# A change to a kernel

A Trainium2 kernel in raw Bass for eight cores. Each change is traced through the code before it is run; then its result is given, and at the end why.

## The inputs

From the reference program:

~~~python
kernel_name = 'mk_seq_postln_d2_jaxref_r8_f47f8d'
~~~

The reference program's inputs, by name, type and shape, before any split over the cores:

~~~text
L0_attn_x: float32 [4, 512, 256]
L0_attn_q_a_w: float32 [256, 192]
L0_attn_q_a_ln_w: float32 [192]
L0_attn_q_b_w: float32 [192, 3072]
L0_attn_kv_a_w: float32 [256, 128]
L0_attn_kv_a_ln_w: float32 [64]
L0_attn_kv_b_w: float32 [64, 4096]
L0_attn_o_w: float32 [2048, 256]
L0_ffn_gate_w: int32 [1024, 256]
L0_ffn_gate_scale: float32 [1024]
L0_ffn_up_w: int32 [1024, 256]
L0_ffn_up_scale: float32 [1024]
L0_ffn_down_w: int32 [256, 1024]
L0_ffn_down_scale: float32 [256]
L1_attn_w_qkv: float32 [256, 768]
L1_attn_w_out: float32 [256, 256]
L1_ffn_up_kernel: float32 [256, 1024]
L1_ffn_up_bias: float32 [1024]
L1_ffn_down_kernel: float32 [1024, 256]
L1_ffn_down_bias: float32 [256]
~~~

## The kernel

This version passes the check below. Parts that the changes do not touch are left out, as marked.

~~~python
from contextlib import ExitStack
import numpy as np
import concourse.bass as bass
from concourse import mybir
F32 = mybir.dt.float32
BF16 = mybir.dt.bfloat16
F32R = mybir.dt.float32r
U32 = mybir.dt.uint32
ALU = mybir.AluOpType
ACT = mybir.ActivationFunctionType
AX = mybir.AxisListType
P = 128
NCORES = 8
B, T, D = 4, 512, 256
SHARE = NCORES // B
TT = T // P
KD = D // P
H = 16
NP = H // 2
LN_EPS, RMS_EPS = 1e-5, 1e-6
NOPE, ROPE, VH, LAT, QL = 128, 64, 128, 64, 192
QH = NOPE + ROPE
QA = QL + LAT + ROPE
QREST = QL - P
SCALE0 = QH ** -0.5
STEPS = ((0, 1), (2,), (3,))
QOFF = (0, P, 0, 0)
PT_ROW = (TT - 1) * P
# ... lines 29 to 34 stand in the diff
KI = I // P
ZERO = 128.0
HD = D // H
OWN = P // SHARE
TO = T // SHARE
TOT = TO // P
HALF = T // 2
ROWS = 32
HG = P // ROWS
NG = H // HG
KEYS = tuple(2 * P * (t + 1) for t in range(TOT))
SPAN = tuple(TO - OWN * j for j in range(TT))
ST_AT = ((0, 0), (0, SPAN[0]), (1, 0), (1, SPAN[2]))
# ... lines 48 to 50 left out
PT_AT = (0, SPAN[0], SPAN[0] + SPAN[1], SPAN[0] + SPAN[1] + SPAN[2])
BS = 32
AMAX_PARTS = 4
BACK_PARTS = 4
NB = 2048 // BS
ROUND = 1.5 * 2.0 ** 22
FP4_MAX = 6.0
BUFS = 4
LAG0, LAG1 = 3, 4
NEG = -3.0e38
# ... lines 61 to 67 stand in the diff
C_ALL = C_HALF + 1
V_GATE, V_UP, V_BIAS, V_LNQ, V_ALL = 0, KI, 2 * KI, 3 * KI, 3 * KI + 2
R_DOWN, R_BIAS, R_LNKV, R_ALL = 0, D, 2 * D, 2 * D + LAT
class Chain:
    def __init__(self, engine, sem):
        self.engine, self.sem, self.n = engine, sem, 0
    def did(self, instruction):
        instruction.then_inc(self.sem, 1)
        self.n += 1
# ... lines 77 to 86 left out
class Prep:
    def __init__(self, sem):
        self.consts_loaded = sem("consts_loaded")
        self.bf_ready = sem("bf_ready")
# ... lines 91 to 99 left out
        self.wk_loaded = sem("wk_loaded")
        self.wv_loaded = sem("wv_loaded")
        self.wq_loaded = [sem(f"wq{g}_loaded") for g in range(GROUPS)]
        self.ow_loaded = [sem(f"ow{g}_loaded") for g in range(GROUPS)]
# ... lines 104 to 109 stand in the diff
        self.l1w_loaded = sem("l1w_loaded")
        self.lnq_scaled = sem("lnq_scaled")
        self.folded = sem("folded")
        self.fold_hi = sem("fold_hi")
        self.fold_lo = sem("fold_lo")
        self.rope_hi = sem("rope_hi")
        self.rope_lo = sem("rope_lo")
        self.wvo_out = sem("wvo_out")
        self.wvo_ready = sem("wvo_ready")
# ... lines 119 to 122 left out
        self.fp4_clipped = sem("fp4_clipped")
        self.fp4_rounded = sem("fp4_rounded")
        self.fp4_ready = sem("fp4_ready")
class Mla(Norm):
    def __init__(self, sem, stage):
# ... lines 128 to 135 left out
        self.lat_ready = sem(stage + "_lat_ready")
# ... lines 137 to 154 left out
        self.ctx_out = sem(stage + "_ctx_out")
# ... lines 156 to 199 left out
def build(nc, w, out):
    ctx = ExitStack()
    with ctx:
        def sb(name, shape, dt=F32):
            return ctx.enter_context(nc.sbuf_tensor(name, shape, dt))
        def sem(name):
            return ctx.enter_context(nc.semaphore(name))
        consts = sb("consts", [P, C_ALL])
        consts_bf = sb("consts_bf", [P, C_BF], BF16)
        zeros_bf = sb("zeros_bf", [P, 2 * P], BF16)
        params = sb("params", [P, V_ALL])
        prows = sb("prows", [P, R_ALL])
        eps = sb("eps", [P, 2])
        lnq_s = sb("lnq_s", [P, 2])
        x_tok = sb("x_tok", [P, TT, D])
        xT = sb("xT", [P, KD, T])
        res = sb("res", [P, TT, D])
        warm_bf = res[:, 0, :].bitcast(BF16)
        bn6 = sb("bn6", [P, TT, 6])
# ... lines 219 to 229 stand in the diff
        owncol_bf = consts_bf[:, C_OWNCOL:C_OWNCOL + OWN]
        sel = consts[:, C_SEL:C_SEL + OWN]
        selpad = consts[:, C_SELPAD:C_SELPAD + 2 * P].rearrange("p (a c) -> p a c", a=2)
        den_rows = consts[:, C_DEN:C_DEN + P]
        sign, half_scale = consts[:, C_SIGN:C_SIGN + 1], consts[:, C_HALF:C_HALF + 1]
        lnq = params[:, V_LNQ:V_LNQ + 2]
        down_scale = prows[:, R_DOWN:R_DOWN + D]
        down_bias = prows[:, R_BIAS:R_BIAS + D]
        lnkv = prows[:, R_LNKV:R_LNKV + LAT]
        eps_ln, eps_rms = eps[:, 0:1], eps[:, 1:2]
        arena = sb("arena", [P, 25988])
        arena_r = sb("arena_r", [P, 14336], F32R)
        def view(memory, at, dims):
            v = memory[:, at:at + int(np.prod(dims))]
            names = "abcd"[:len(dims)]
            if len(dims) == 1:
                return v
            return v.rearrange(f"p ({' '.join(names)}) -> p {' '.join(names)}", **dict(zip(names, dims)))
        class At:
            def __init__(self, memory, at=0):
                self.memory, self.at = memory, at
            def take(self, dims):
                v = view(self.memory, self.at, dims)
# ... lines 253 to 258 stand in the diff
        codes_at = r.at
        codes = [r.take([KD * I]) for _ in range(3)]
        wg, wu = (codes[m].rearrange("p (k i) -> p k i", k=KD) for m in range(2))
        wd = codes[2].rearrange("p (i d) -> p i d", i=KI)
        pT_at = At(arena)
        pT = [pT_at.take([(TT + 1) * PT_ROW]) for _ in range(2)]
        a.at = pT_at.at
        ctxT = a.take([NP, T])
        wvo = a.take([NP, D])
        fp4_at = a.at
        probs = [a.take([sum(PROBS)]) for _ in range(2)]
        ctab, stab = a.take([TT, ROPE]), a.take([TT, ROPE])
        crow, srow = a.take([T]), a.take([T])
        qkv = a.take([TT, QA])
        kaug = a.take([TT, 3 * LAT])
        kT = a.take([2, T])
        sq, qT = view(arena, a.at, [TT, QL + LAT]), a.take([2, T])
        krot, rot = view(arena, a.at, [2, TT, ROPE]), a.take([2, T])
        wqa = a.take([KD, QA])
        wkvT = a.take([2, H, LAT])
# ... lines 279 to 286 stand in the diff
        w4_up, w4_down = view(arena_r, 0, [KD, I]), view(arena_r, KD * I, [KI, D])
        q_at = r.at
        gate = f.take([BUFS, HALF])
        h_whole = f.take([BUFS, HALF])
        o = At(arena, fp4_at)
        offsets = [o.take([NB, BS]) for _ in range(2)]
        r = At(arena_r, codes_at)
        xoT = f.take([KD, TO])
        x_own = f.take([TOT, D])
        qA = r.take([NG, TO])
        kA, kB = r.take([NG, T]), r.take([NG, T])
        vaug = f.take([TT, H, ROWS])
        pT1 = [o.take([sum(SPAN)]) for _ in range(PT_BUFS)]
        nmax1 = f.take([2, TOT])
        diag = r.take([2, TO + OWN])
        ones = r.take([P])
        q_apart = view(arena_r, q_at, [H, TO])
        queries = view(arena_r, q_at, [H * TO + OWN])
        assert q_at + H * TO <= codes_at
        r = At(arena_r, q_at)
        x_parts1 = [r.take([KD, TO]) for _ in range(2)]
        h_parts1 = r.take([BUFS, 2, TO])
        ctx1 = f.take([NG, TO])
        ctx1n = f.take([NG, TO])
        inverse, inverse_rows = f.take([2, TOT * HG]), f.take([2, TOT * HG, ROWS])
        newton4 = f.take([4, TT])
        assert f.at <= fp4_at
        def w4_natural(m):
            return (w4_up, w4_down)[m].rearrange("p a b -> p (a b)")
        def probs_of(hh, q):
# ... lines 317 to 323 stand in the diff
        st_bank = ((bank[2], bank[3]), (bank[4], bank[5]))
        k_bank, q_bank, v_bank = ((bank[6], bank[4]), (bank[0], bank[7])), (bank[6], bank[4]), (bank[5], bank[6])
        def ctx1_of(i):
            return bank[6 + i % 2][:, 0:TO]
        def sums1_of(i):
            return bank[6 + i % 2][:, TO:TO + TOT * HG]
# ... lines 330 to 334 left out
        m1, f1, m2, f2 = Mla(sem, "mla"), Ffn(sem, "ffn0"), Mha(sem, "mha"), Ffn(sem, "ffn1")
        stored = sem("stored")
        block = ctx.enter_context(nc.Block())
        @block.sync
# ... lines 339 to 366 stand in the diff
            sp.wait_ge(stored, 16 * TOT)
        @block.gpsimd
        def _(pool):
            pool.memset(eps[:, 0:1], LN_EPS).then_inc(g.cleared, 1)
# ... lines 371 to 380 stand in the diff
                    pool.wait_ge(g.ints_loaded[m], 16)
                of = slice(part * KD * I // CAST_PARTS, (part + 1) * KD * I // CAST_PARTS)
                pool.tensor_scalar(codes[m][:, of], codes[m][:, of].bitcast(F32), -ZERO, None, ALU.add).then_inc(g.ints_cast, 1)
            for n in range(NP):
                for hh in range(2):
                    for q in range(TT):
                        pool.wait_ge(m1.inverted, 3 * (2 * n + hh) + (1, 1, 2, 3)[q])
# ... lines 388 to 393 stand in the diff
            root = Chain(pool, g.root_chain)
            def newton(z, half, tiles, nth):
                of = slice(half * tiles // 2, (half + 1) * tiles // 2)
# ... lines 397 to 399 left out
                root.did(pool.tensor_scalar(y, y, ROOT_GUESS, None, ALU.mult))
                for step in range(ROOT_STEPS):
                    root.wait()
                    root.did(pool.tensor_tensor(t, y, y, ALU.mult))
                    root.wait()
                    root.did(pool.tensor_tensor(t, t, minus, ALU.mult))
                    root.wait()
                    root.did(pool.tensor_scalar(t, t, 1.5, None, ALU.add))
                    root.wait()
                    if step < ROOT_STEPS - 1:
                        root.did(pool.tensor_tensor(y, t, y, ALU.mult))
# ... lines 411 to 417 stand in the diff
                    pool.wait_ge(g.fp4_step[m], step)
                else:
                    pool.wait_ge(g.fp4_offsets, m + 1)
                pool.tensor_tensor(blocks, blocks, by, op).then_inc(g.fp4_step[m], 1)
            for step in range(3):
                fp4_round(0, step)
            newton(m1, 1, TT, 1)
            fp4_round(1, 0)
            fp4_round(1, 1)
            pool.wait_ge(m1.res_done, 2)
            pool.memset(vaug.rearrange("p a b c -> p (a b c)"), 0.0).then_inc(g.cleared, 1)
            pool.wait_ge(g.cleared, 4)
            pool.memset(vaug[:, :, :, HD:HD + 1], 1.0).then_inc(g.cleared, 1)
            newton(f1, 0, TT, 2)
# ... lines 432 to 438 stand in the diff
            pool.wait_ge(f1.scaled, 2)
            pool.tensor_scalar(ones, zeros_bf[:, 0:P], 1.0, None, ALU.add).then_inc(g.cleared, 1)
            pool.tensor_copy(diag[:, :, TO:TO + OWN], zeros_bf[:, 0:2 * OWN].rearrange("p (a b) -> p a b", a=2)).then_inc(g.cleared, 1)
            fp4_scale(1)
            for m in range(2):
                pool.wait_ge(g.fp4_rounded, BACK_PARTS * (m + 1))
                pool.tensor_copy(w4_natural(m), offsets[m].rearrange("p n k -> p (n k)")).then_inc(g.fp4_ready, 1)
        @block.tensor
        def _(pe):
            def transposed(z, source, half, ready):
                for t in (2 * half, 2 * half + 1):
                    pe.wait_ge(ready, t + 1)
                    for k in range(KD):
                        at = k * HALF + t % 2 * P
                        last = pe.transpose(bank[half][:, at:at + P], source[:, t, k * P:(k + 1) * P], ident)
                last.then_inc(z.xs_T, 1)
            def keep_busy(products):
                for _ in range(products):
                    pe.matmul(bank[2][:, 0:4 * P], ident_bf, consts_bf[:, 0:4 * P], start=True, stop=True)
            z = m1
            pe.wait_ge(g.warm, 1)
            for _ in range(WARM):
                pe.matmul(bank[7][:, :], warm_bf[:, 0:P], warm_bf, start=True, stop=True)
            pe.wait_ge(g.xT_loaded, 16)
            pe.wait_ge(g.qa_loaded, 16)
            for t in range(TT):
                for k in range(KD):
                    last = pe.matmul(qa_bank[t][:, 0:QA], xT[:, k, t * P:(t + 1) * P], wqa[:, k, :],
                                     start=(k == 0), stop=(k == KD - 1))
                last.then_inc(z.qa_out, 1)
            def latents_T(order):
                for c in order:
                    for t in range(TT):
# ... lines 472 to 483 stand in the diff
                                        (slice(QREST, P), 1, slice(P, QL))):
                        at = (k * GH + h) * LAT
# ... lines 486 to 491 stand in the diff
                pe.matmul(to[:, :], w_lo[:, n, r, :], qn_hi[:, 0, :], start=False, stop=False)
                pe.matmul(to[:, :], w_hi[:, n, 1, r, :], qn_hi[:, 1, :], start=False, stop=False)
                return pe.matmul(to[:, :], w_hi[0:QREST, n, 1, r, :], qn_lo[0:QREST, 1, :], start=False, stop=True)
            def fold_rope(n):
                pe.wait_ge(g.fold_hi, 2 * (n // 2 + 1))
                pe.wait_ge(g.fold_lo, 2 * (n // 2 + 1))
                pe.wait_ge(g.rope_lo, 2 if n < ROPE_FIRST else 4)
# ... lines 499 to 501 left out
            def scores(n, hh, i, first):
                if not first:
# ... lines 504 to 507 left out
                for q in STEPS[i]:
                    to, wide, o = scores_bank[i], (q + 1) * P, QOFF[q]
                    pe.matmul(to[:, o:o + wide], qT[:, hh, q * P:(q + 1) * P], kT[:, hh, 0:wide], start=True, stop=False)
                    last = pe.matmul(to[:, o + q * P:o + wide], ident_bf, causal_bf, start=False, stop=True)
                last.then_inc(z.scored, 1)
            def transpose_probs(n, hh, i):
# ... lines 514 to 517 left out
                to = pT_bank[(3 * hh + i) % 2]
                for q in STEPS[i]:
                    for j in range(q + 1):
                        o = QOFF[q] + j * P
                        last = pe.transpose(to[:, o:o + P], probs_of(hh, q)[:, j * P:(j + 1) * P], ident)
                last.then_inc(z.probs_T, 1)
            def contexts(n):
                for i in range(3):
# ... lines 526 to 531 stand in the diff
                                         pT[hh][:, j * (PT_ROW + P):j * PT_ROW + T], start=(j == 0), stop=(j == TT - 1))
# ... lines 533 to 542 stand in the diff
                                     owT[:, GH * i + h, :], start=True, stop=True)
                last.then_inc(g.wvo_out, 1)
            def project(half, t, pairs):
                for c in pairs:
                    first, end = c == t % 2 == 0, c == NP - 1 and t % 2 == 1
                    last = pe.matmul(out_banks[half][:, (t % 2) * D:(t % 2 + 1) * D], ctxT[:, c, t * P:(t + 1) * P], wvo[:, c, :],
                                     start=first, stop=end)
                return last
            def head(n, hh, first=False, fold=False):
                last = (n, 0) if hh else (n - 1, 1)
# ... lines 553 to 562 stand in the diff
                        pe.wait_ge(z.nope_B, n + 1)
                        fold_nope(n + 1)
                    if i == 2 and n == NP - 1 and not hh:
# ... lines 566 to 573 stand in the diff
            pe.wait_ge(z.lat_d, 2)
# ... lines 575 to 585 stand in the diff
                head(n, 1)
            transpose_probs(NP - 1, 1, 0)
            pe.wait_ge(z.ctx_out, NP - 1)
            project(0, 0, range(EARLY, NP - 1))
            for i in (1, 2):
                transpose_probs(NP - 1, 1, i)
            project(0, 1, range(NP - 1))
            contexts(NP - 1)
            pe.wait_ge(z.exped, 8 * NP)
            project(1, 2, range(2))
            pe.wait_ge(z.ctx_out, NP)
            for t in (0, 1):
                last = project(0, t, (NP - 1,))
            last.then_inc(z.proj_out, 1)
            project(1, 2, range(2, NP))
            project(1, 3, range(EARLY))
            transposed(f1, x_tok, 0, z.ln_done)
            project(1, 3, range(EARLY, NP)).then_inc(z.proj_out, 1)
            def ffn(z, halves, inputs, hidden, ups, downs, lag):
                steps = halves * KI
                for u in range(steps + lag):
# ... lines 607 to 609 left out
                    if u < steps:
# ... lines 611 to 615 left out
                        for m, weights in enumerate(ups):
                            to = bank[2 + u % BUFS][:, m * HALF:(m + 1) * HALF]
# ... lines 618 to 629 left out
                    for t in range(2):
                        for part in range(2):
                            to, first, end = (bank[6 + half], 0, 1) if halves == 2 else (bank[6 + t], t, t)
                            last = pe.matmul(to[:, t * D:(t + 1) * D],
                                             hidden[:, (u - lag) % BUFS, part, t * P:(t + 1) * P], downs[:, i, :],
                                             start=(i == part == 0 and t == first), stop=(i == KI - 1 and part == 1 and t == end))
                        if halves == 1 and i == KI - 1 and t == 0:
                            last.then_inc(z.h_used, 1)
                    last.then_inc(z.h_used, 1)
            pe.wait_ge(g.ints_cast, 3 * CAST_PARTS)
# ... lines 640 to 645 stand in the diff
                    for k in range(KD):
                        last = pe.matmul(to, wk1[:, k, i * P:(i + 1) * P], xT[:, k, half * HALF:(half + 1) * HALF],
                                         start=(k == 0), stop=(k == KD - 1))
                    if i % 2:
                        last.then_inc(z.k_out, 1)
            def values_out(half):
                for t in (2 * half, 2 * half + 1):
                    for k in range(KD):
                        last = pe.matmul(v_bank[half][:, (t % 2) * D:(t % 2 + 1) * D], xT[:, k, t * P:(t + 1) * P],
                                         wv1[:, k, :], start=(k == 0), stop=(k == KD - 1))
# ... lines 656 to 672 left out
            for i in range(NG):
                if i % 2 == 0:
                    pe.wait_ge(z.k_ready, i // 2 + 1)
                to = q_bank[i // 2][:, (i % 2) * TO:(i % 2 + 1) * TO]
# ... lines 677 to 685 left out
            def rows(h):
                if h:
                    pe.wait_ge(z.maxed, TOT * h)
                for t in range(TOT):
                    to = rows_of(t)
# ... lines 691 to 693 left out
            def columns(h):
                if h >= 2:
                    pe.wait_ge(z.exped, 2 * (h - 1))
                for first, (wide, narrow) in enumerate(((0, TT - 1), (1, TT - 2))):
                    for keys in (kA, kB):
                        for j in (wide, narrow):
                            bank_j, at = ST_AT[j]
# ... lines 701 to 703 left out
                for part in range(2):
                    to = st_bank[h % 2][part]
# ... lines 706 to 767 left out
            pe.wait_ge(z.maxed, TOT * H)
# ... lines 769 to 783 left out
        def _(act):
# ... lines 785 to 803 left out
            for c, width in enumerate((QL, LAT)):
# ... lines 805 to 808 left out
            def cut_fold(i):
                act.wait_ge(g.folded, i + 1)
                for k in range(2):
                    act.activation(w_hi[:, 2 * i:2 * i + 2, k, 0, :],
                                   qfold_bank[i][:, k * GH * LAT:(k + 1) * GH * LAT].rearrange("p (a b) -> p a b", a=2),
                                   ACT.Copy, scale=lnq_s[:, k:k + 1]).then_inc(g.fold_hi, 1)
            def cut_rope(of, k):
                act.activation(w_hi[:, of, k, 1, :], wr[:, k, of], ACT.Copy, scale=lnq_s[:, k:k + 1]).then_inc(g.rope_hi, 1)
            def latents_kept(order):
                for c in order:
# ... lines 819 to 831 stand in the diff
                if n:
                    act.wait_ge(z.scored, 6 * n - 3 + 3 * hh)
                rows = slice(0, LAT) if hh == 0 else slice(LAT, P)
# ... lines 835 to 837 left out
            def values_folded(i):
                act.wait_ge(g.wvo_out, i + 1)
                copy(wvo[:, 2 * i:2 * i + 2, :].rearrange("p a b -> p (a b)"), vo_bank[i][:, :]).then_inc(g.wvo_ready, 1)
# ... lines 841 to 852 left out
                copy(pT[hh][:, 0:2 * P], banked[:, 0:2 * P])
                copy(pT[hh][:, PT_ROW + P:PT_ROW + 2 * P], banked[:, 2 * P:3 * P]).then_inc(z.pT_copied[0], 1)
# ... lines 855 to 873 stand in the diff
                            contexts_kept(n - 1)
                    if n < NP - 1 and hh:
                        nope(n + 1, 1)
            copy_probs(NP - 1, 1)
            contexts_kept(NP - 1)
            act.wait_ge(z.n_out, NP)
            for part in range(CLEAR_PARTS):
                of = slice(part * H // CLEAR_PARTS, (part + 1) * H // CLEAR_PARTS)
                copy(q_apart[:, of, :], zeros_bf[:].unsqueeze(1).broadcast_to([P, H // CLEAR_PARTS, TO])).then_inc(g.apart_cleared, 1)
            inverse_deviation(m1, 0, TT, 1)
# ... lines 884 to 908 left out
            def keys_kept(half):
                for i in range(NG // 2):
# ... lines 911 to 913 left out
            def values_kept(half):
                act.wait_ge(z.v_out, half + 1)
                act.wait_ge(g.cleared, 5)
                copy(vaug[:, 2 * half:2 * half + 2, :, 0:HD],
                     v_bank[half][:, :].rearrange("p (t h d) -> p t h d", t=2, h=H)).then_inc(z.v_ready, 1)
            inputs_kept(0)
            inverse_deviation(f1, 1, TT, 1)
# ... lines 921 to 926 stand in the diff
                               scale=sign).then_inc(z.q_first, 1)
            def queries_apart(engine_copy, r):
                of = slice(ROWS * r, ROWS * r + ROWS)
# ... lines 930 to 943 left out
            def exps1(h, part):
# ... lines 945 to 947 left out
                at = PT_AT[2 * part]
                act.activation(pT1[h % PT_BUFS][:, at:at + ST_WIDE[part]], st_of(h, part), ACT.Exp).then_inc(z.exped, 1)
# ... lines 950 to 959 left out
            act.wait_ge(z.pv_done, NG)
            copy(ctx1[:, NG - 1, :], ctx1_of(NG - 1)).then_inc(z.ctx_kept, 1)
# ... lines 962 to 964 left out
            for t in range(TOT):
                act.wait_ge(z.xs_T, t + 1)
                copy(x_parts1[0][:, :, t * P:(t + 1) * P], bank[t][:, 0:D].rearrange("p (k c) -> p k c", k=KD)).then_inc(z.xT_hi, 1)
# ... lines 968 to 981 left out
        def _(dve):
# ... lines 983 to 1012 left out
            dve.wait_ge(g.tables_loaded, 48)
# ... lines 1014 to 1030 left out
            dve.tensor_tensor(qkv[:, :, 0:QL], qkv[:, :, 0:QL], rms[:, 0, :].unsqueeze(2).broadcast_to([P, TT, QL]), ALU.mult)\
               .then_inc(z.lat_ready, 1)
            dve.wait_ge(g.lnq_scaled, 1)
            low = slice(QREST, P)
            def fold_low(i):
                dve.wait_ge(g.fold_hi, 2 * i + 2)
                of = slice(2 * i, 2 * i + 2)
                first, second = (qfold_bank[i][:, k * GH * LAT:(k + 1) * GH * LAT].rearrange("p (a b) -> p a b", a=2)
                                 for k in range(2))
                dve.scalar_tensor_tensor(w_lo[:, of, 0, :], first, lnq_s[:, 0:1], w_hi[:, of, 0, 0, :].bitcast(F32),
                                         ALU.mult, ALU.subtract).then_inc(g.fold_lo, 1)
                dve.scalar_tensor_tensor(w_hi[low, of, 1, 0, :], second[low], lnq_s[low, 1:2],
                                         w_hi[low, of, 1, 0, :].bitcast(F32), ALU.mult, ALU.subtract).then_inc(g.fold_lo, 1)
# ... lines 1044 to 1060 left out
            def copy_probs(n, hh, i):
                dve.wait_ge(z.probs_T, 6 * n + 3 * hh + i + 1)
                q, = STEPS[i]
                at = q * P
                to = pT[hh][:, at:at + (q + 1) * PT_ROW].rearrange("p (j c) -> p j c", c=PT_ROW)[:, :, 0:P]
                copy(to, pT_bank[(3 * hh + i) % 2][:, 0:(q + 1) * P].rearrange("p (j c) -> p j c", c=P)).then_inc(z.pT_copied[i], 1)
# ... lines 1067 to 1088 left out
            chain4 = Chain(dve, g.fp4_chain)
            def fp4_largest(part):
                m, part = divmod(part, AMAX_PARTS)
                if part == 0:
                    dve.wait_ge(g.fp4_loaded[m], 16)
                of, cols = (slice(part * width // AMAX_PARTS, (part + 1) * width // AMAX_PARTS) for width in (NB, KD * I))
                chain4.did(dve.tensor_reduce(amax[:, m, of], fp4[m][:, cols].rearrange("p (n k) -> p n k", k=BS), AX.X, ALU.max,
                                             apply_absolute_value=True))
            def fp4_nudge(part):
                m, part = divmod(part, AMAX_PARTS)
                cols = slice(part * KD * I // AMAX_PARTS, (part + 1) * KD * I // AMAX_PARTS)
                bits = fp4[m][:, cols].bitcast(U32)
                chain4.wait()
                chain4.did(dve.tensor_scalar(bits, bits, 0xFFFF0000, 0x8000, ALU.bitwise_and, ALU.bitwise_or))
            def fp4_scales():
                chain4.wait()
                chain4.did(dve.tensor_scalar(amax, amax, 1e-30, None, ALU.max))
                chain4.wait()
                chain4.did(dve.tensor_scalar(steps4.bitcast(U32), amax.bitcast(U32), 0x7F800000, None, ALU.bitwise_and))
                chain4.wait()
                dve.tensor_scalar(floor4, steps4, 0.25 * ROUND, None, ALU.mult)
                dve.tensor_scalar(unit4.bitcast(U32), steps4.bitcast(U32), 0x7F800000, None, ALU.bitwise_xor)
# ... lines 1111 to 1117 stand in the diff
                dve.scalar_tensor_tensor(offsets[m], offsets[m], ROUND, floor4[:, m, :].unsqueeze(2).broadcast_to([P, NB, BS]),
# ... lines 1119 to 1125 stand in the diff
                dve.wait_ge(g.fp4_step[m], 4)
                dve.transpose(offsets[m].rearrange("p n k -> p (n k)")[:, cols], fp4[m][:, cols]).then_inc(g.fp4_rounded, 1)
            for c, rows in enumerate((P, QREST)):
                dve.wait_ge(z.lat_a, c + 1)
# ... lines 1130 to 1142 stand in the diff
                    last = (n, 0) if hh else (n - 1, 1)
                    for i in range(3):
                        if i == 0 and n + hh:
                            inverses(*last, 2)
                        maxima(n, hh, i)
                        if i:
# ... lines 1149 to 1154 stand in the diff
                                rope_sum(n + 1, 0)
                            if i == 2:
# ... lines 1157 to 1173 stand in the diff
            def low_inputs(z, half, inputs):
                of = slice(half * HALF, (half + 1) * HALF)
                dve.wait_ge(z.xT_hi, half + 1)
                dve.tensor_tensor(inputs[1][:, :, of], bank[half][:, :].rearrange("p (k t) -> p k t", k=KD),
# ... lines 1178 to 1185 left out
            for half in range(2):
                dve.wait_ge(z.proj_out, half + 1)
                of = slice(2 * half, 2 * half + 2)
# ... lines 1189 to 1193 left out
                else:
                    normalise(z, half, TT, x_tok)
# ... lines 1196 to 1201 stand in the diff
                                  down_scale.unsqueeze(1).broadcast_to([P, 2, D]), ALU.mult).then_inc(z.scaled, 1)
                dve.wait_ge(z.scaled, half + 1)
                dve.tensor_tensor(res[:, of, :], res[:, of, :], x_tok[:, of, :], ALU.add).then_inc(z.res_done, 1)
            for u in range(2 * KI + 1):
                if u < 2 * KI:
                    dve.wait_ge(z.gated, u + 1)
                    dve.scalar_tensor_tensor(h_whole[:, u % BUFS, :], bank[2 + u % BUFS][:, HALF:2 * HALF],
# ... lines 1209 to 1214 left out
                if u == BUFS:
                    normalise(m1, 1, TT, x_tok)
# ... lines 1217 to 1229 left out
            def low_keys(half):
                for i in range(NG // 2):
                    dve.wait_ge(z.k_first, 2 * half + i + 1)
                    of = (slice(None), slice(2 * i, 2 * i + 2), slice(half * HALF, (half + 1) * HALF))
                    dve.tensor_tensor(kB[of], k_bank[half][i][:, :].rearrange("p (a b) -> p a b", a=2), kA[of].bitcast(F32),
                                      ALU.subtract).then_inc(z.k_ready, 1)
            low_keys(0)
            dve.wait_ge(z.own_T, 1)
# ... lines 1238 to 1243 stand in the diff
                                         half_scale, qA[:, 2 * i:2 * i + 2, :].bitcast(F32), ALU.mult, ALU.add)\
                    .then_inc(z.q_ready, 1)
            dve.wait_ge(z.q_ready, 2)
            dve.wait_ge(g.apart_cleared, CLEAR_PARTS)
            for r in (0, 1):
                of = slice(ROWS * r, ROWS * r + ROWS)
# ... lines 1250 to 1281 left out
            for t in range(TOT):
                dve.wait_ge(z.proj_out, t + 1)
                dve.tensor_tensor(res[:, t, :], bank[t][:, 0:D], x_own[:, t, :], ALU.add).then_inc(z.res_done, 1)
# ... lines 1285 to 1293 left out
            dve.tensor_tensor(x_own, x_own, down_bias.unsqueeze(1).broadcast_to([P, TOT, D]), ALU.add).then_inc(z.scaled, 1)
            for u in range(KI):
                low_hidden(z, u, h_parts1)
            for t in range(TOT):
                dve.wait_ge(z.h_used, KI + t)
                dve.wait_ge(z.scaled, 1)
                dve.tensor_tensor(res[:, t, :], bank[6 + t][:, t * D:(t + 1) * D], x_own[:, t, :], ALU.add).then_inc(z.res_done, 1)
# ... lines 1301 to 1312 left out
def _constants(share):
# ... lines 1314 to 1324 left out
    first = (np.arange(P) % ROWS) < HD
# ... lines 1326 to 1333 left out
def kernel(L0_attn_x, L0_attn_q_a_w, L0_attn_q_a_ln_w, L0_attn_q_b_w, L0_attn_kv_a_w, L0_attn_kv_a_ln_w,
# ... lines 1335 to 1350 left out
    shared["gate_codes"] = _tiled(np.asarray(L0_ffn_gate_w).T).reshape(P, -1)
    shared["up_codes"] = _tiled(np.asarray(L0_ffn_up_w).T).reshape(P, -1)
    shared["down_codes"] = _tiled(np.asarray(L0_ffn_down_w).T).reshape(P, -1)
# ... lines 1354 to 1358 left out
    for name, at in (("wq1", 0), ("wk1", D)):
        heads = qkv[:, at:at + D].reshape(D, H, 1, HD)
        shared[name] = _tiled(np.concatenate([heads, heads], axis=2).reshape(D, H * ROWS))
    shared["wv1"] = _tiled(qkv[:, 2 * D:])
# ... lines 1363 to 1369 left out
    for core in range(NCORES):
        batch, share = divmod(core, SHARE)
        maps.append(dict(shared, x_tok=np.ascontiguousarray(_tiled(x[batch])), xT=np.ascontiguousarray(_tiled(x[batch].T)),
                         consts=_constants(share)))
# ... lines 1374 to 1386 left out
~~~

## The check

Each version is built for the chip and then run in the instruction-level simulator with its race detector on. The run must end, and the outputs must be finite and agree with the reference within bounds. A version can fail by a data race, a semaphore race, a deadlock, NaN or inf, wrong values, a read of memory that it has not written, or a refusal by the build. The simulator fills memory that was never written with NaN and refuses most reads of bytes that still belong to an earlier tile.

## Change 1, to the kernel above

~~~diff
--- before.py
+++ after.py
@@ -29,6 +29,9 @@
 PROBS = (P, 2 * P, 3 * P, 4 * P)
 EARLY = 3
 ROPE_FIRST = 2
+FOLD_FIRST = 2
+VALUES_FROM = 3
+FP4_FROM = 4
 GROUPS = 4
 GH = H // GROUPS
 I = 1024
@@ -61,7 +64,7 @@
 ROOT_GUESS, ROOT_STEPS = 1.835257e-20, 3
 CAST_PARTS = 8
 CLEAR_PARTS = 4
-CAST_FROM = 4
+CAST_FROM = 6
 WARM, BUSY = 10, (9, 2, 5)
 C_IDENT, C_CAUSAL, C_OWNROW, C_OWNCOL, C_BF = 0, P, 2 * P, 4 * P, 4 * P + OWN
 C_SEL, C_SELPAD, C_DEN, C_SIGN, C_HALF = C_BF, C_BF + OWN, C_BF + OWN + 2 * P, C_BF + OWN + 3 * P, C_BF + OWN + 3 * P + 1
@@ -104,6 +107,8 @@
         self.wr_loaded = sem("wr_loaded")
         self.tables_loaded = sem("tables_loaded")
         self.rows_loaded = sem("rows_loaded")
+        self.prows_loaded = sem("prows_loaded")
+        self.rope_rest_loaded = sem("rope_rest_loaded")
         self.x_loaded = sem("x_loaded")
         self.ints_loaded = [sem(f"ints{m}_loaded") for m in range(3)]
         self.fp4_loaded = [sem(f"fp4_{m}_loaded") for m in range(2)]
@@ -219,11 +224,7 @@
         mv = sb("mv", [P, TT, 2])
         lnv = sb("lnv", [P, TT])
         rstd = sb("rstd", [P, TT])
-        fp4 = [sb(f"fp4_{m}", [P, KD * I]) for m in range(2)]
-        wq1 = sb("wq1", [P, KD, NG * P])
-        wk1 = sb("wk1", [P, KD, NG * P])
-        wv1 = sb("wv1", [P, KD, D])
-        wo1 = sb("wo1", [P, NG, D])
+        late = sb("late", [P, 2 * KD * I + 2 * KD * NG * P + KD * D + NG * D])
         ident, ident_bf = consts[:, C_IDENT:C_IDENT + P], consts_bf[:, C_IDENT:C_IDENT + P]
         causal_bf = consts_bf[:, C_CAUSAL:C_CAUSAL + P]
         ownrow_bf = consts_bf[:, C_OWNROW:C_OWNROW + 2 * P]
@@ -253,6 +254,14 @@
                 self.at += int(np.prod(dims))
                 assert self.at <= self.memory.shape[1], (self.at, dims)
                 return v
+        n4 = KD * I
+        l = At(late)
+        fp4 = [l.take([n4]) for _ in range(2)]
+        wq1, wk1 = l.take([KD, NG * P]), l.take([KD, NG * P])
+        wv1, wo1 = l.take([KD, D]), l.take([NG, D])
+        l = At(late)
+        wqT, owT = l.take([H, QL]), l.take([H, D])
+        assert H * QL <= 2 * n4 <= H * QL + GH * D
         a, r = At(arena), At(arena_r)
         w_hi, w_lo = r.take([NP, 2, 2, P]), r.take([NP, 2, P])
         qn_hi, qn_lo = r.take([2, T]), r.take([2, T])
@@ -279,8 +288,6 @@
         wr = a.take([2, NP, P])
         nmax, psum, weight, ssq, lnr, rms = (a.take([2, TT]) for _ in range(6))
         amax, steps4, floor4, unit4, back4 = (a.take([2, NB]) for _ in range(5))
-        wqT = view(arena, 0, [H, QL])
-        owT = view(arena, pT_at.at, [H, D])
         f, r = At(arena), At(arena_r)
         x_parts = [r.take([KD, T]) for _ in range(2)]
         h_parts = r.take([BUFS, 2, HALF])
@@ -317,7 +324,7 @@
             return probs[hh][:, sum(PROBS[:q]):sum(PROBS[:q + 1])]
         bank = [ctx.enter_context(nc.psum_tensor(f"bank{i}", [P, 512], F32)) for i in range(8)]
         qa_bank, lat_bank = (bank[2], bank[5], bank[6], bank[0]), (bank[5], bank[6], bank[0], bank[2])
-        qfold_bank, vo_bank = (bank[3], bank[4], bank[1], bank[7]), (bank[3], bank[4], bank[7], bank[3])
+        qfold_bank, vo_bank = (bank[3], bank[4], bank[7], bank[7]), (bank[7],) * GROUPS
         scores_bank, pT_bank, fold_bank, n_bank, ctx_bank = bank[0:3], bank[3:5], bank[5], bank[6], bank[7]
         out_banks = (bank[6], bank[1])
         rows_bank = (bank[0], bank[1])
@@ -339,28 +346,36 @@
         def _(sp):
             sp.dma_start(xT[:], w["xT"]).then_inc(g.xT_loaded, 16)
             sp.dma_start(wqa, w["wqa"]).then_inc(g.qa_loaded, 16)
+            sp.dma_start(lnkv, w["prows"][:, R_LNKV:R_LNKV + LAT].broadcast_to([P, LAT])).then_inc(g.tables_loaded, 16)
+            sp.dma_start(ctab, w["cos_tok"]).then_inc(g.tables_loaded, 16)
+            sp.dma_start(stab, w["sin_tok"]).then_inc(g.tables_loaded, 16)
+            sp.dma_start(consts[:, 0:C_OWNROW], w["consts"][:, 0:C_OWNROW]).then_inc(g.consts_loaded, 16)
             sp.dma_start(wkvT[:, 0], w["wkvT"][:, 0]).then_inc(g.wk_loaded, 16)
-            for i in range(GROUPS):
-                sp.dma_start(wqT[:, GH * i:GH * i + GH, :], w["wqT"][:, GH * i:GH * i + GH, :]).then_inc(g.wq_loaded[i], 16)
-                if i == 1:
-                    sp.dma_start(prows[:], w["prows"].broadcast_to([P, R_ALL])).then_inc(g.tables_loaded, 16)
-                    sp.dma_start(ctab, w["cos_tok"]).then_inc(g.tables_loaded, 16)
-                    sp.dma_start(stab, w["sin_tok"]).then_inc(g.tables_loaded, 16)
-                if i == 2:
-                    sp.dma_start(consts[:], w["consts"]).then_inc(g.consts_loaded, 16)
-                    sp.dma_start(wr[:, :, 0:ROPE_FIRST, :], w["wr"][:, :, 0:ROPE_FIRST, :]).then_inc(g.wr_loaded, 16)
+            def queries_in(i):
+                of = slice(GH * i, GH * i + GH)
+                sp.dma_start(wqT[:, of, :], w["wqT"][:, of, :]).then_inc(g.wq_loaded[i], 16)
+            queries_in(0)
+            sp.dma_start(wr[:, :, 0:ROPE_FIRST, :], w["wr"][:, :, 0:ROPE_FIRST, :]).then_inc(g.wr_loaded, 16)
+            queries_in(1)
             sp.dma_start(crow, w["cos_rows"]).then_inc(g.rows_loaded, 16)
             sp.dma_start(srow, w["sin_rows"]).then_inc(g.rows_loaded, 16)
+            queries_in(2)
+            sp.dma_start(wr[:, :, ROPE_FIRST:NP, :], w["wr"][:, :, ROPE_FIRST:NP, :]).then_inc(g.rope_rest_loaded, 16)
+            queries_in(3)
             sp.dma_start(wkvT[:, 1], w["wkvT"][:, 1]).then_inc(g.wv_loaded, 16)
             for i in range(GROUPS):
-                sp.dma_start(owT[:, GH * i:GH * i + GH, :], w["owT"][:, GH * i:GH * i + GH, :]).then_inc(g.ow_loaded[i], 16)
-                if i == 1:
-                    sp.dma_start(wr[:, :, ROPE_FIRST:NP, :], w["wr"][:, :, ROPE_FIRST:NP, :]).then_inc(g.ow_loaded[i], 16)
+                of = slice(GH * i, GH * i + GH)
+                sp.dma_start(owT[:, of, :], w["owT"][:, of, :]).then_inc(g.ow_loaded[i], 16)
+            sp.dma_start(consts[:, C_OWNROW:C_ALL], w["consts"][:, C_OWNROW:C_ALL]).then_inc(g.consts_loaded, 16)
+            sp.dma_start(prows[:, 0:R_LNKV], w["prows"][:, 0:R_LNKV].broadcast_to([P, R_LNKV])).then_inc(g.prows_loaded, 16)
             sp.dma_start(x_tok[:], w["x_tok"]).then_inc(g.x_loaded, 16)
-            for m, name in enumerate(("fp4_up", "fp4_down")):
-                sp.dma_start(fp4[m][:], w[name]).then_inc(g.fp4_loaded[m], 16)
+            sp.wait_ge(g.folded, GROUPS)
+            sp.dma_start(fp4[0], w["fp4_up"]).then_inc(g.fp4_loaded[0], 16)
+            sp.wait_ge(g.wvo_out, 1)
+            sp.dma_start(fp4[1], w["fp4_down"]).then_inc(g.fp4_loaded[1], 16)
+            sp.wait_ge(g.wvo_out, GROUPS)
             for to, name in ((wq1, "wq1"), (wk1, "wk1"), (wv1, "wv1"), (wo1, "wo1")):
-                sp.dma_start(to[:], w[name]).then_inc(g.l1w_loaded, 16)
+                sp.dma_start(to, w[name]).then_inc(g.l1w_loaded, 16)
             for t in range(TOT):
                 sp.wait_ge(f2.ln_done, t + 1)
                 sp.dma_start(out[:, t, :], x_tok[:, t, :]).then_inc(stored, 16)
@@ -371,10 +386,7 @@
             pool.memset(eps[:, 1:2], RMS_EPS).then_inc(g.cleared, 1)
             pool.memset(zeros_bf[:], 0.0).then_inc(g.cleared, 1)
             pool.wait_ge(g.consts_loaded, 16)
-            pool.tensor_copy(consts_bf[:], consts[:, 0:C_BF]).then_inc(g.bf_ready, 1)
-            pool.wait_ge(m1.lat_ready, 1)
-            for m, name in enumerate(("gate_codes", "up_codes", "down_codes")):
-                pool.dma_start(codes[m], w[name]).then_inc(g.ints_loaded[m], 16)
+            pool.tensor_copy(consts_bf[:, 0:C_OWNROW], consts[:, 0:C_OWNROW]).then_inc(g.bf_ready, 1)
             def codes_cast(part):
                 m, part = divmod(part, CAST_PARTS)
                 if part == 0:
@@ -388,6 +400,12 @@
                         probs_q = probs_of(hh, q)
                         pool.tensor_tensor(probs_q, probs_q, weight[:, hh, q:q + 1].broadcast_to([P, PROBS[q]]), ALU.mult)\
                             .then_inc(m1.weights, 1)
+                    if n == hh == 0:
+                        for m, name in enumerate(("gate_codes", "up_codes", "down_codes")):
+                            pool.dma_start(codes[m], w[name]).then_inc(g.ints_loaded[m], 16)
+                    if n == 1 and not hh:
+                        pool.wait_ge(g.consts_loaded, 32)
+                        pool.tensor_copy(consts_bf[:, C_OWNROW:C_BF], consts[:, C_OWNROW:C_BF]).then_inc(g.bf_ready, 1)
                     for u in range(2 * (2 * n + hh) - CAST_FROM, 2 * (2 * n + hh) - CAST_FROM + 2):
                         if 0 <= u < 3 * CAST_PARTS:
                             codes_cast(u)
@@ -411,7 +429,7 @@
                     else:
                         pool.tensor_tensor(rstd[:, of], t, y, ALU.mult).then_inc(z.rstd_ready, 1)
             def fp4_round(m, step):
-                blocks = fp4[m][:].rearrange("p (n k) -> p n k", k=BS)
+                blocks = fp4[m].rearrange("p (n k) -> p n k", k=BS)
                 op, by = ((ALU.add, offsets[m]), (ALU.subtract, offsets[m]),
                           (ALU.mult, unit4[:, m, :].unsqueeze(2).broadcast_to([P, NB, BS])))[step]
                 if step:
@@ -432,7 +450,7 @@
             fp4_round(1, 2)
             def fp4_scale(m):
                 pool.wait_ge(g.fp4_clipped, m + 1)
-                blocks = fp4[m][:].rearrange("p (n k) -> p n k", k=BS)
+                blocks = fp4[m].rearrange("p (n k) -> p n k", k=BS)
                 pool.tensor_tensor(blocks, blocks, back4[:, m, :].unsqueeze(2).broadcast_to([P, NB, BS]), ALU.mult)\
                     .then_inc(g.fp4_step[m], 1)
             fp4_scale(0)
@@ -472,12 +490,7 @@
                         src = (qkv[:, t, 0:P], qkv[:, t, P:2 * P], kaug[:, t, 0:P], kaug[:, t, LAT:3 * LAT])[c]
                         last = pe.transpose(lat_bank[c][:, t * P:(t + 1) * P], src, ident)
                     last.then_inc(z.lat_T, 1)
-            pe.wait_ge(g.wk_loaded, 16)
-            for i in range(GROUPS):
-                if i == GROUPS - 1:
-                    pe.wait_ge(g.consts_loaded, 16)
-                    pe.wait_ge(z.lat_ready, 1)
-                    latents_T((0, 1))
+            def fold_weights(i):
                 pe.wait_ge(g.wq_loaded[i], 16)
                 for h in range(GH):
                     for rows, k, of in ((slice(0, P), 0, slice(0, P)), (slice(0, QREST), 1, slice(P, QL)),
@@ -486,6 +499,12 @@
                         last = pe.matmul(qfold_bank[i][rows, at:at + LAT], wqT[:, GH * i + h, of],
                                          wkvT[:, 0, GH * i + h, :], start=True, stop=True)
                 last.then_inc(g.folded, 1)
+            pe.wait_ge(g.wk_loaded, 16)
+            fold_weights(0)
+            pe.wait_ge(g.consts_loaded, 16)
+            pe.wait_ge(z.lat_ready, 1)
+            latents_T((0, 1))
+            fold_weights(1)
             def fold_queries(to, n, r):
                 pe.matmul(to[:, :], w_hi[:, n, 0, r, :], qn_hi[:, 0, :], start=True, stop=False)
                 pe.matmul(to[:, :], w_hi[:, n, 0, r, :], qn_lo[:, 0, :], start=False, stop=False)
@@ -526,6 +545,10 @@
                     pe.wait_ge(z.pT_copied[i], 2 * n + 2)
                 if n:
                     pe.wait_ge(z.ctx_out, n)
+                if n < GROUPS - FOLD_FIRST:
+                    pe.wait_ge(g.fold_lo, 2 * (FOLD_FIRST + n + 1))
+                elif n < GROUPS + VALUES_FROM - 1:
+                    pe.wait_ge(g.wvo_ready, n - VALUES_FROM + 2)
                 for j in range(TT):
                     for hh in range(2):
                         last = pe.matmul(ctx_bank[LAT * hh:LAT * hh + LAT, j * P:T], kaug[:, j, 2 * LAT:3 * LAT],
@@ -533,10 +556,7 @@
                 last.then_inc(z.pv_done, 1)
             def fold_values(i):
                 pe.wait_ge(g.wv_loaded, 16)
-                pe.wait_ge(g.ow_loaded[i], 32 if i == 1 else 16)
-                pe.wait_ge(g.fold_lo, 2 * (1, 2, 4, 1)[i])
-                if i == 3:
-                    pe.wait_ge(g.wvo_ready, 1)
+                pe.wait_ge(g.ow_loaded[i], 16)
                 for h in range(GH):
                     r = LAT * (h % 2)
                     last = pe.matmul(vo_bank[i][r:r + LAT, (h // 2) * D:(h // 2 + 1) * D], wkvT[:, 1, GH * i + h, :],
@@ -553,10 +573,18 @@
                 scores(n, hh, 0, first)
                 if hh and n:
                     contexts(n - 1)
+                if (n, hh) == (0, 1):
+                    fold_weights(FOLD_FIRST)
+                if (n, hh) == (2, 0):
+                    pe.wait_ge(z.ctx_out, 1)
+                    fold_weights(FOLD_FIRST + 1)
+                if not hh and VALUES_FROM <= n < VALUES_FROM + GROUPS:
+                    pe.wait_ge(z.ctx_out, n - 1)
+                    fold_values(n - VALUES_FROM)
+                if (n, hh) == (0, 1):
+                    pe.wait_ge(g.fold_lo, 2 * FOLD_FIRST)
                 for i in range(3):
-                    if first:
-                        fold_values(i + 1)
-                    else:
+                    if not first:
                         transpose_probs(*last, i)
                     if i == 2 and fold:
                         fold_rope(n + 1)
@@ -566,8 +594,6 @@
                         pe.wait_ge(z.nope_B, NP)
                         pe.wait_ge(z.ctx_out, EARLY)
                         project(0, 0, range(EARLY))
-                    if first and i == 0:
-                        pe.wait_ge(g.fold_lo, 6)
                     if i < 2:
                         scores(n, hh, i + 1, first)
             pe.wait_ge(z.lat_a, 2)
@@ -575,11 +601,9 @@
             fold_rope(0)
             latents_T((2, 3))
             fold_nope(0)
-            fold_values(0)
             pe.wait_ge(g.bf_ready, 1)
             pe.wait_ge(z.lat_a, 4)
             head(0, 0, first=True, fold=True)
-            pe.wait_ge(g.wvo_ready, GROUPS)
             head(0, 1)
             for n in range(1, NP):
                 head(n, 0, fold=n < NP - 1)
@@ -640,6 +664,8 @@
             ffn(f1, 2, x_parts, h_parts, (wg, wu), wd, LAG0)
             z = m2
             pe.wait_ge(g.l1w_loaded, 64)
+            pe.wait_ge(g.consts_loaded, 32)
+            pe.wait_ge(g.bf_ready, 2)
             def keys_out(half):
                 for i in range(NG):
                     to = k_bank[half][i // 2][:, (i % 2) * HALF:(i % 2 + 1) * HALF]
@@ -819,13 +845,11 @@
                     act.wait_ge(z.lat_T, c + 1)
                     copy((qn_hi[:, 0, :], qn_hi[:, 1, :], kT[:, 0, :], kT[:, 1, :])[c], lat_bank[c][:, :]).then_inc(z.lat_a, 1)
             cut_fold(0)
-            cut_fold(1)
             act.wait_ge(g.wr_loaded, 16)
             for k in range(2):
                 cut_rope(slice(0, ROPE_FIRST), k)
-            cut_fold(2)
             latents_kept((0, 1))
-            cut_fold(3)
+            cut_fold(1)
             latents_kept((2, 3))
             def nope(n, hh):
                 act.wait_ge(z.n_out, n + 1)
@@ -855,19 +879,19 @@
             def contexts_kept(n):
                 act.wait_ge(z.pv_done, n + 1)
                 copy(ctxT[:, n, :], ctx_bank[:, :]).then_inc(z.ctx_out, 1)
-            values_folded(0)
-            act.wait_ge(g.ow_loaded[1], 32)
-            cut_rope(slice(ROPE_FIRST, NP), 0)
             for n in range(NP):
                 for hh in range(2):
                     for i in range(3):
                         if i == 0 and n + hh:
                             copy_probs(*((n, 0) if hh else (n - 1, 1)))
                         exps(n, hh, i)
-                        if n + hh == 0:
-                            values_folded(i + 1)
-                            if i == 0:
-                                cut_rope(slice(ROPE_FIRST, NP), 1)
+                        if n + hh == 0 and i < 2:
+                            act.wait_ge(g.rope_rest_loaded, 16)
+                            cut_rope(slice(ROPE_FIRST, NP), i)
+                        if i == 0 and (n, hh) in ((0, 1), (2, 0)):
+                            cut_fold(FOLD_FIRST + n // 2)
+                        if i == 0 and not hh and VALUES_FROM <= n < VALUES_FROM + GROUPS:
+                            values_folded(n - VALUES_FROM)
                         if n < NP - 1 and hh and i == 0:
                             nope(n + 1, 0)
                         if n and hh and i == 1:
@@ -921,6 +945,7 @@
             keys_kept(0)
             values_kept(0)
             inputs_kept(1)
+            act.wait_ge(g.consts_loaded, 32)
             for i in range(NG // 2):
                 act.wait_ge(z.q_out, i + 1)
                 act.activation(qA[:, 2 * i:2 * i + 2, :], q_bank[i][:, :].rearrange("p (a b) -> p a b", a=2), ACT.Copy,
@@ -1111,7 +1136,7 @@
                 chain4.did(dve.tensor_scalar(back4, steps4, 0.5, None, ALU.mult))
             def fp4_powers(m):
                 chain4.wait()
-                chain4.did(dve.tensor_scalar(offsets[m].rearrange("p n k -> p (n k)").bitcast(U32), fp4[m][:].bitcast(U32),
+                chain4.did(dve.tensor_scalar(offsets[m].rearrange("p n k -> p (n k)").bitcast(U32), fp4[m].bitcast(U32),
                                              0x7F800000, None, ALU.bitwise_and))
             def fp4_offset(m):
                 chain4.wait()
@@ -1119,7 +1144,7 @@
                                          ALU.mult, ALU.max).then_inc(g.fp4_offsets, 1)
             def fp4_clip(m):
                 dve.wait_ge(g.fp4_step[m], 3)
-                dve.tensor_scalar(fp4[m][:], fp4[m][:], FP4_MAX / 2, -FP4_MAX / 2, ALU.min, ALU.max).then_inc(g.fp4_clipped, 1)
+                dve.tensor_scalar(fp4[m], fp4[m], FP4_MAX / 2, -FP4_MAX / 2, ALU.min, ALU.max).then_inc(g.fp4_clipped, 1)
             def fp4_back(part):
                 m, part = divmod(part, BACK_PARTS)
                 cols = slice(part * KD * I // BACK_PARTS, (part + 1) * KD * I // BACK_PARTS)
@@ -1130,13 +1155,11 @@
                 dve.tensor_tensor(qn_lo[0:rows, c, :], lat_bank[c][0:rows, :], qn_hi[0:rows, c, :].bitcast(F32),
                                   ALU.subtract).then_inc(z.lat_d, 1)
             fold_low(1)
-            fold_low(2)
             dve.wait_ge(g.rows_loaded, 32)
             rope_start(0)
             rope_swapped(0)
             rope_sum(0, 0)
             rope_sum(0, 1)
-            fold_low(3)
             for n in range(NP):
                 fold = n < NP - 1
                 for hh in range(2):
@@ -1149,6 +1172,8 @@
                             inverses(n, hh, i - 1)
                         if i and n + hh == 0:
                             (cut_rope_first, cut_rope_second)[i - 1](slice(ROPE_FIRST, NP), i + 2)
+                        if i == 1 and (n, hh) in ((0, 1), (2, 0)):
+                            fold_low(FOLD_FIRST + n // 2)
                         if fold and hh:
                             if i == 0:
                                 rope_swapped(n + 1)
@@ -1157,17 +1182,16 @@
                                 rope_sum(n + 1, 1)
                         if i and n + hh:
                             copy_probs(*last, i)
-                        u = 2 * (n - 1) + hh
+                        u = 2 * (n - FP4_FROM) + hh
                         if i == 0 and 0 <= u < 2 * AMAX_PARTS:
                             fp4_largest(u)
                             fp4_nudge(u)
-                        if i == 0 and u == 2 * AMAX_PARTS:
-                            fp4_scales()
                     if fold and not hh:
                         rope_start(n + 1)
             inverses(NP - 1, 1, 2)
             for i in (1, 2):
                 copy_probs(NP - 1, 1, i)
+            fp4_scales()
             for m in range(2):
                 fp4_powers(m)
                 fp4_offset(m)
@@ -1196,6 +1220,7 @@
                     low_inputs(f1, 0, x_parts)
             z = f1
             def sums(half):
+                dve.wait_ge(g.prows_loaded, 16)
                 dve.wait_ge(z.h_used, (half + 1) * KI)
                 of = slice(2 * half, 2 * half + 2)
                 dve.tensor_tensor(res[:, of, :], bank[6 + half][:, :].rearrange("p (t d) -> p t d", t=2),
@@ -1238,6 +1263,7 @@
             copy(xoT.rearrange("p a b -> p (a b)"), bank[2][:, :]).then_inc(z.ownT_d, 1)
             dve.wait_ge(z.own_out, 1)
             copy(x_own.rearrange("p a b -> p (a b)"), bank[3][:, :]).then_inc(z.own_kept, 1)
+            dve.wait_ge(g.consts_loaded, 32)
             for i in range(NG // 2):
                 dve.wait_ge(z.q_first, i + 1)
                 dve.scalar_tensor_tensor(qA[:, 2 * i:2 * i + 2, :], q_bank[i][:, :].rearrange("p (a b) -> p a b", a=2),
~~~

### Trace

1. Hunks, in order.
- New constants FOLD_FIRST, VALUES_FROM, FP4_FROM; CAST_FROM goes from 4 to 6.
- New semaphores prows_loaded and rope_rest_loaded.
- fp4, wq1, wk1, wv1, wo1, wqT and owT become views of one buffer, `late`; wqT and owT leave the arena.
- qfold_bank groups 2 and 3 and every vo_bank group move to bank 7.
- SP's loads are reordered. consts is loaded by two DMAs, both on consts_loaded; prows by two DMAs on two semaphores; fp4 and layer 1 weights come after waits on folded and wvo_out.
- Pool copies consts_bf in two parts and starts the code DMAs after the first probabilities.
- PE: fold_weights(2), fold_weights(3) and all of fold_values move into the heads; contexts gains waits.
- ACT and DVE: cut_fold, values_folded, fold_low and the fp4 steps move; waits for 32 on consts_loaded and for prows_loaded are added.

2. Do the `late` views fit and alias safely? KD*I = 2048, so fp4 fills columns 0..4096. NG = 4, so wq1 and wk1 take 1024 each (to 6144), wv1 512 (to 6656), wo1 1024 (to 7680). The buffer is 4096 + 2048 + 512 + 1024 = 7680. wqT has 16*192 = 3072 columns and owT runs 3072..7168. The assert reads 3072 <= 4096 <= 4096, which holds. fp4[0] overwrites wqT after `sp.wait_ge(g.folded, GROUPS)`. fp4[1], 2048..4096, covers the end of wqT and exactly owT group 0, after wvo_out 1. The rest waits for wvo_out 4. Each increment sits on the last matmul of its group, and the Trainium skill's page "TensorE: Matmul & The Clock Gate" says matmuls end in program order. The aliasing is ordered.

3. Is bank 7 shared safely? fold_weights(2) runs in head(0,1), before any contexts. ACT's cut_fold(2) raises fold_hi to 6, DVE's fold_low(2) waits for `2 * i + 2` = 6 and raises fold_lo to 6. contexts(0), in head(1,1), waits `2 * (FOLD_FIRST + n + 1)` = 6. fold_weights(3), in head(2,0), waits for ctx_out 1; contexts(1) waits for fold_lo 8. fold_values(0), at n = 3, waits for ctx_out 2, and contexts(2) waits for wvo_ready 2-3+2 = 1. The last, fold_values(3) at n = 6, waits for ctx_out 5, and contexts(5) waits for wvo_ready 4. Every alternation on this bank has a wait.

4. Banks 3 and 4 still hold fold groups 0 and 1. The first transposes into them are in head(0,1), after `pe.wait_ge(g.fold_lo, 2 * FOLD_FIRST)` = 4. DVE's fold follows ACT's, so both readers are done. The removed wait for wvo_ready GROUPS guarded reads of wvo: the first project is in head(7,0), and contexts(5), earlier on PE, already waited for 4.

5. Can the moved blocks form a cycle? In head(0,1), PE issues scores and fold_weights(2), then transposes (0,0). ACT then does copy_probs, exps(0,1,0) and cut_fold(2). DVE reaches fold_low(2) at i = 1, after maxima that need only scores(0,1,1), which PE issues without needing fold_low(2). fold_rope(4), in head(3,0), needs fold_hi and fold_lo 6, and fold_rope(6), in head(5,0), needs 8; groups 2 and 3 are cut at (0,1) and (2,0). No cycle appears. fp4_largest(0) is at n = 4, after folded reaches 4 at n = 2; fp4_largest(4) is at n = 6, after wvo_out 1 at n = 3. u ends at 7, so all eight parts run before fp4_scales.

6. Casts: u = 2*(2n+hh)-6 covers 0 and 1 at (1,1) and 22 and 23 at (7,0), all 24 parts. The codes lie at 8192..14336 of arena_r (4096 + 2048 + 1024 + 1024 before them), so they share no columns with the fold weights. The late start of their DMAs costs only time.

7. rope_rest_loaded has one DMA and is waited for at 16 before cut_rope. prows_loaded has one DMA and `sums` waits for 16. tables_loaded has three DMAs and DVE waits for 48; rows_loaded has two and is waited for at 32. l1w_loaded has four and PE waits for 64. In each, the wait needs the full total.

8. consts_loaded: SP issues `consts[:, 0:C_OWNROW]` with +16 and, later, `consts[:, C_OWNROW:C_ALL]` with +16. Pool does `pool.wait_ge(g.consts_loaded, 16)` before copying columns 0..256, and PE does `pe.wait_ge(g.consts_loaded, 16)` before latents_T uses ident. Does anything keep the second DMA from being in flight before those waits pass? Between the two starts SP has queries_in, wr, crow, srow, wkvT and owT loads, all plain starts. The first SP wait is `sp.wait_ge(g.folded, GROUPS)`, after both. Nothing there makes SP wait for the first consts DMA.

9. Could the shared queue order them? "DMA: Bandwidth & Descriptors" in the Trainium skill says that completion is not FIFO per issuing engine, that each transfer's engines post separate increments, and that with two DMAs in flight on one semaphore a wait for the first can be met by early increments of the second. Here 16 can be made of, for example, 15 from the first and 1 from the second. Pool would then copy ident or causal columns that have not landed. Many transfers stand between, so the time margin is wide, but time is not an order.

10. Is the old form the same? Before, consts_loaded had one DMA and 16 was its total. ow_loaded[1] had two DMAs and both its users waited for 32. The new partial wait is therefore a new kind in the printed lines. The waits for 32 added on Pool, PE, ACT and DVE are full totals and sound.

11. keep_busy reads `consts_bf[:, 0:4 * P]`, whose upper half now needs bf_ready 2. Its calls are left out; PE waits for bf_ready 2 before the second layer. Whether a call comes earlier cannot be read here.

12. Weighing. Aliasing, bank 7 and the wait order close by named lines. The partial wait for 16 on consts_loaded does not close: increments of two unordered DMAs can meet it. That is unordered on every schedule as far as a race detector is concerned, even where the timing happens to work. The data race on ident or causal would be its consequence. The forecast is a semaphore race, with some chance that the detector takes DMAs on one queue as ordered and the version passes.

Verdict before the run: it fails with a semaphore race (chance of passing: 14 in 100).

### Result

The version failed with a semaphore race.

~~~text
SemaphoreRace: SP (I-72) increments semaphore 100:consts_loaded from 16 to 32 and is not ordered after Pool (I-95)'s wait for it >= 16, which can be met by SP (I-57) (incremented it to 16) and also by this update: on hardware the wait may pass after either.
~~~

## Trying a fix

Steps 8 and 9 found this fault. On consts_loaded (semaphore 100), SP's I-57 makes 16 and SP's I-72 makes 32, and Pool's I-95 waits for 16 with nothing ordering I-72 after it. PE's wait for 16 has the same slip. The second load can count elsewhere; prows_loaded, waited for only at its new full total of 32, serves.

~~~diff
--- before.py
+++ after.py
@@ -367,5 +367,5 @@
                 of = slice(GH * i, GH * i + GH)
                 sp.dma_start(owT[:, of, :], w["owT"][:, of, :]).then_inc(g.ow_loaded[i], 16)
-            sp.dma_start(consts[:, C_OWNROW:C_ALL], w["consts"][:, C_OWNROW:C_ALL]).then_inc(g.consts_loaded, 16)
+            sp.dma_start(consts[:, C_OWNROW:C_ALL], w["consts"][:, C_OWNROW:C_ALL]).then_inc(g.prows_loaded, 16)
             sp.dma_start(prows[:, 0:R_LNKV], w["prows"][:, 0:R_LNKV].broadcast_to([P, R_LNKV])).then_inc(g.prows_loaded, 16)
             sp.dma_start(x_tok[:], w["x_tok"]).then_inc(g.x_loaded, 16)
@@ -405,5 +405,5 @@
                             pool.dma_start(codes[m], w[name]).then_inc(g.ints_loaded[m], 16)
                     if n == 1 and not hh:
-                        pool.wait_ge(g.consts_loaded, 32)
+                        pool.wait_ge(g.prows_loaded, 32)
                         pool.tensor_copy(consts_bf[:, C_OWNROW:C_BF], consts[:, C_OWNROW:C_BF]).then_inc(g.bf_ready, 1)
                     for u in range(2 * (2 * n + hh) - CAST_FROM, 2 * (2 * n + hh) - CAST_FROM + 2):
@@ -665,5 +665,5 @@
             z = m2
             pe.wait_ge(g.l1w_loaded, 64)
-            pe.wait_ge(g.consts_loaded, 32)
+            pe.wait_ge(g.prows_loaded, 32)
             pe.wait_ge(g.bf_ready, 2)
             def keys_out(half):
@@ -946,5 +946,5 @@
             values_kept(0)
             inputs_kept(1)
-            act.wait_ge(g.consts_loaded, 32)
+            act.wait_ge(g.prows_loaded, 32)
             for i in range(NG // 2):
                 act.wait_ge(z.q_out, i + 1)
@@ -1221,5 +1221,5 @@
             z = f1
             def sums(half):
-                dve.wait_ge(g.prows_loaded, 16)
+                dve.wait_ge(g.prows_loaded, 32)
                 dve.wait_ge(z.h_used, (half + 1) * KI)
                 of = slice(2 * half, 2 * half + 2)
@@ -1264,5 +1264,5 @@
             dve.wait_ge(z.own_out, 1)
             copy(x_own.rearrange("p a b -> p (a b)"), bank[3][:, :]).then_inc(z.own_kept, 1)
-            dve.wait_ge(g.consts_loaded, 32)
+            dve.wait_ge(g.prows_loaded, 32)
             for i in range(NG // 2):
                 dve.wait_ge(z.q_first, i + 1)
~~~

consts_loaded now has one DMA and its waits for 16 need the full count. prows_loaded has two DMAs, 32 in all, and all five of its waits ask for 32, so no partial wait is left. Both DMAs start before SP's first wait, so no cycle arises, and no semaphore is added. The remaining risk is a second fault, likely in left-out readers of consts_bf or in the moved blocks; a pass is more likely than not. Chance of passing: 77 in 100.

The patched version passed the check.

The pass confirms that no partial wait remains on `consts_loaded`; the patched version was not run on a chip. The fault is cured, the split load stays, and no check is quieted. Sharing `prows_loaded` adds a little more order than needed: `sums` now also waits for the rest of `consts`, and the readers of that rest also wait for `prows`. A semaphore of its own would keep the two loads apart.

## Why change 1 failed

A wait for at least a count holds back what follows only if every increment that could help reach the count is among those it means, or is ordered after the wait or after them. The Trainium skill's page "DMA: Bandwidth & Descriptors" gives the chip's ground: each transfer's engines add their own counts. Before the change, the single `sp.dma_start(consts[:], w["consts"])` made 16 the whole total.

A chip could be harmed: Pool may copy identity or causal columns that have not landed, though the loads between make it unlikely in time (not run).

The trace in hindsight. Steps 8 and 9 decided it. Step 10 rightly found the full total in the old form. Step 1 is wrong in its list of moves, without effect on the verdict: `qfold_bank` group 3 and `vo_bank` group 2 were already `bank[7]`, and `fold_values` 1 to 3 were already called inside the first head. Step 4 names only part of what the removed wait for `wvo_ready` guarded: it also held the transposes of head(0,1) off banks 3 and 4, where the old `vo_bank` had groups 0, 1 and 3. The result settles the doubt in step 12 whether the detector takes DMAs on one queue as ordered: it does not here. Step 11 rested on left-out `keep_busy` calls; the patched version keeps both copies into `consts_bf` and passed, so the check found no fault there.

To carry over. When one load is split into several DMAs, check every wait on its semaphore: a wait below the new total needs either its own semaphore or an issuer that starts the later DMA only after that wait has passed or after the DMAs that it counts have landed.
